# Scheduling of the last batch's output projection on the tensor engine over the final two attention chunks

A Trainium2 kernel in raw Bass, reviewed for correctness before it was run.

## The reference

~~~python
import numpy as np
import jax
import jax.numpy as jnp
def _softmax(x, axis=-1):
    return jax.nn.softmax(x, axis=axis)
def _gelu(x):
    return jax.nn.gelu(x, approximate=True)
def _silu(x):
    return jax.nn.silu(x)
def _sigmoid(x):
    return jax.nn.sigmoid(x)
def _layernorm(x, axis=-1, eps=1e-05):
    m = jnp.mean(x, axis=axis, keepdims=True)
    v = jnp.var(x, axis=axis, keepdims=True)
    return (x - m) / jnp.sqrt(v + eps)
def _scatter_add(tgt, idx, src, axis=0):
    return tgt.at[idx].add(src)
def _segment_sum(src, seg, n):
    return jax.ops.segment_sum(src, seg, n)
kernel_name = 'mk_seq_preln_d1_jaxref_r8_99ad74'
def setup_inputs(seed: int=0):
    np.random.seed(seed)
    _w = jnp.asarray
    def _L0_attn_setup():
        import jax, jax.numpy as jnp
        import numpy as np
        import math
        HIDDEN = 512
        NUM_HEADS = 32
        HEAD_DIM = HIDDEN // NUM_HEADS
        SCALE = 1.0 / HEAD_DIM
        def _alibi_slopes(n_heads: int) -> np.ndarray:
            cp2 = 2 ** math.floor(math.log2(n_heads))
            base = 2 ** (-2 ** (-(math.log2(cp2) - 3)))
            slopes = base ** np.arange(1, cp2 + 1, dtype=np.float32)
            if cp2 != n_heads:
                extra_base = 2 ** (-2 ** (-(math.log2(2 * cp2) - 3)))
                n_rem = min(cp2, n_heads - cp2)
                extra = extra_base ** np.arange(1, 1 + 2 * n_rem, 2, dtype=np.float32)
                slopes = np.concatenate([slopes, extra])
            return slopes.astype(np.float32)
        key = jax.random.key(seed)
        k1, k2, k3, k4, k5 = jax.random.split(key, 5)
        B, S = (2, 256)
        return {'hidden_states': jax.random.normal(k1, (B, S, HIDDEN), dtype=jnp.float32), 'w_attn': jax.random.normal(k2, (HIDDEN, 3 * HIDDEN), dtype=jnp.float32) * 0.02, 'b_attn': jnp.zeros((3 * HIDDEN,), dtype=jnp.float32), 'w_proj': jax.random.normal(k3, (HIDDEN, HIDDEN), dtype=jnp.float32) * 0.02, 'b_proj': jnp.zeros((HIDDEN,), dtype=jnp.float32)}
    _L0_attn_in = _L0_attn_setup()
    def _L0_ffn_setup():
        import jax, jax.numpy as jnp
        import numpy as np
        HIDDEN = 512
        INTER = 1376
        key = jax.random.key(seed)
        k0, k1, k2, k3 = jax.random.split(key, 4)
        scale_h = 1.0 / np.sqrt(HIDDEN)
        scale_i = 1.0 / np.sqrt(INTER)
        return {'x': jax.random.normal(k0, (4, 32, HIDDEN), dtype=jnp.float32), 'w_gate': jax.random.normal(k1, (INTER, HIDDEN), dtype=jnp.float32) * scale_h, 'w_up': jax.random.normal(k2, (INTER, HIDDEN), dtype=jnp.float32) * scale_h, 'w_down': jax.random.normal(k3, (HIDDEN, INTER), dtype=jnp.float32) * scale_i}
    _L0_ffn_in = _L0_ffn_setup()
    _d = {'L0_attn_hidden_states': _L0_attn_in['hidden_states'], 'L0_attn_w_attn': _L0_attn_in['w_attn'], 'L0_attn_b_attn': _L0_attn_in['b_attn'], 'L0_attn_w_proj': _L0_attn_in['w_proj'], 'L0_attn_b_proj': _L0_attn_in['b_proj'], 'L0_ffn_w_gate': _L0_ffn_in['w_gate'], 'L0_ffn_w_up': _L0_ffn_in['w_up'], 'L0_ffn_w_down': _L0_ffn_in['w_down']}
    _x0 = _d['L0_attn_hidden_states']
    _d['L0_attn_hidden_states'] = jax.random.normal(jax.random.fold_in(jax.random.key(seed), 1), (4, 512, 512), dtype=_x0.dtype)
    del _x0
    return _d
def reference(L0_attn_hidden_states, L0_attn_w_attn, L0_attn_b_attn, L0_attn_w_proj, L0_attn_b_proj, L0_ffn_w_gate, L0_ffn_w_up, L0_ffn_w_down):
    def _L0_attn_ref(hidden_states, w_attn, b_attn, w_proj, b_proj):
        import jax, jax.numpy as jnp
        import numpy as np
        import math
        HIDDEN = 512
        NUM_HEADS = 32
        HEAD_DIM = HIDDEN // NUM_HEADS
        SCALE = 1.0 / HEAD_DIM
        def _alibi_slopes(n_heads: int) -> np.ndarray:
            cp2 = 2 ** math.floor(math.log2(n_heads))
            base = 2 ** (-2 ** (-(math.log2(cp2) - 3)))
            slopes = base ** np.arange(1, cp2 + 1, dtype=np.float32)
            if cp2 != n_heads:
                extra_base = 2 ** (-2 ** (-(math.log2(2 * cp2) - 3)))
                n_rem = min(cp2, n_heads - cp2)
                extra = extra_base ** np.arange(1, 1 + 2 * n_rem, 2, dtype=np.float32)
                slopes = np.concatenate([slopes, extra])
            return slopes.astype(np.float32)
        B, S, _ = hidden_states.shape
        H, D = (NUM_HEADS, HEAD_DIM)
        qkv = hidden_states @ w_attn + b_attn
        q, k, v = jnp.split(qkv, 3, axis=-1)
        q = q.reshape(B, S, H, D)
        k = k.reshape(B, S, H, D)
        v = v.reshape(B, S, H, D)
        scores = jnp.einsum('bqhd,bkhd->bhqk', q, k) * SCALE
        slopes = jnp.asarray(_alibi_slopes(H))
        pos = jnp.arange(S)
        rel = pos[None, :] - pos[:, None]
        bias = slopes[:, None, None] * rel[None, :, :]
        causal = rel <= 0
        scores = jnp.where(causal[None, None], scores + bias[None], -jnp.inf)
        attn = jax.nn.softmax(scores, axis=-1)
        out = jnp.einsum('bhqk,bkhd->bqhd', attn, v).reshape(B, S, HIDDEN)
        return out @ w_proj + b_proj
    def _L0_ffn_ref(x, w_gate, w_up, w_down):
        import jax, jax.numpy as jnp
        import numpy as np
        HIDDEN = 512
        INTER = 1376
        gate = jax.nn.silu(jnp.einsum('bsh,ih->bsi', x, w_gate))
        up = jnp.einsum('bsh,ih->bsi', x, w_up)
        return jnp.einsum('bsi,hi->bsh', gate * up, w_down)
    x = L0_attn_hidden_states
    x = x + _L0_attn_ref(_layernorm(x, axis=-1), L0_attn_w_attn, L0_attn_b_attn, L0_attn_w_proj, L0_attn_b_proj)
    x = x + _L0_ffn_ref(_layernorm(x, axis=-1), L0_ffn_w_gate, L0_ffn_w_up, L0_ffn_w_down)
    return x
_drawn_inputs = setup_inputs
def setup_inputs(seed=0):
    import zlib
    import numpy as np
    out = dict(_drawn_inputs(seed))
    spreads = {'L0_attn_b_attn': (0.0, 0.1), 'L0_attn_b_proj': (0.0, 0.1)}
    factors = {}
    for name, (base, spread) in spreads.items():
        noise = np.random.default_rng([zlib.crc32(name.encode()), seed]).standard_normal(out[name].shape)
        drawn = base * np.exp(spread * noise) if base else spread * noise
        out[name] = jnp.asarray(drawn.astype(out[name].dtype))
    for name, factor in factors.items():
        out[name] = (out[name] * factor).astype(out[name].dtype)
    return out
~~~

## The kernel before

This version deadlocked:

~~~text
DeadlockException: Deadlock detected!
simulate(): machine quiescent with 26 timeline(s) still parked — deadlock:
  core 0 I-1298: parked on SemWait { wait: SyncWait { sync_type: semaphore, id: 151, ant_name: Some("exp_done"), wait_mode: sem_ge_imm, wait_value: Some(366), wait_reg: None }, receive_overhead_ns: 35 }
  core 0 I-1300: parked on DeviceAcquire { device: Engine { engine: Pool, component: WAIT_STAGE }, role: OTHER, parts: DeviceParts { mask: 65535, mode: 0 } }
  core 0 I-1302: parked on DeviceAcquire { device: Engine { engine: Pool, component: WAIT_STAGE }, role: OTHER, parts: DeviceParts { mask: 65535, mode: 0 } }
  core 0 I-1304: parked on DeviceAcquire { device: Engine { engine: Pool, component: WAIT_STAGE }, role: OTHER, parts: DeviceParts { mask: 65535, mode: 0 } }
  core 0 I-1306: parked on DeviceAcquire { device: Engine { engine: Pool, component: WAIT_STAGE }, role: OTHER, parts: DeviceParts { mask: 65535, mode: 0 } }
  core 0 I-1308: parked on DeviceAcquire { device: Engine { engine: Pool, component: WAIT_STAGE }, role: OTHER, parts: DeviceParts { mask: 65535, mode: 0 } }
  core 0 I-1310: parked on DeviceAcquire { device: Engine { engine: Pool, component: WAIT_STAGE }, role: OTHER, parts: DeviceParts { mask: 65535, mode: 0 } }
  core 0 I-1312: parked on DeviceAcquire { device: Engine { engine: Pool, component: WAIT_STAGE }, role: OTHER, parts: DeviceParts { mask: 65535, mode: 0 } }
[cut]
~~~

Parts that the change does not touch are left out, as marked.

~~~python
from contextlib import ExitStack
import numpy as np
import concourse.bass as bass
from concourse import mybir
F32 = mybir.dt.float32
F32R = mybir.dt.float32r
BF16 = mybir.dt.bfloat16
ACT = mybir.ActivationFunctionType
ALU = mybir.AluOpType
AX = mybir.AxisListType
P = 128
B, S, D = 4, 512, 512
H, HD = 32, 16
F = 1376
KT = D // P
TT = S // P
HG = P // HD
G = H // HG
NQ = H // 4
QG = NQ // G
SLOTS = 4
FT = (F + P - 1) // P
EPS = 1e-5
NEG = -1e30
Q_TERM = (0, 1, 2, 0, 1, 0)
K_TERM = (0, 0, 0, 1, 1, 2)
TERMS = len(Q_TERM)
ROW_X = TERMS * HD
K_MAX = ROW_X + 1
K_SUM = ROW_X + 5
FINE = 32
N_FINE = S // FINE - 1
K_EXP = K_SUM + N_FINE
T_TILES, S_TILES = ((0,), (1, 3), (2,)), ((3,), (2,), (0, 1))
WIDE = (512, 512, 256)
COL0 = (0, 512, 1024)
NBLK = sum(WIDE) // P
BM_AT, BM_N = (12, 8, 3), (4, 3, 3)
PT_RING = 6
VH = HD + 1
HEADS, CHUNKS, GROUPS = B * H, B * NQ, B * G
AHEAD = 8
CB = CHUNKS // B
MADE = ((("V", 2, 0), ("V", 3, 0)), (("Q", 3, 0), ("K", 3, 0)), (("P", 0, -1), ("P", 1, -1)), (("P", 2, -1), ("P", 3, -1)),
        (("Q", 0, 1), ("K", 0, 1)), (("Q", 1, 1), ("K", 1, 1)), (("V", 0, 1), ("V", 1, 1)), (("Q", 2, 1), ("K", 2, 1)))
MADE_BANK = ((5, 7), (5, 7), (7, 5), (5, 7), (5, 7), (5, 7), (5, 7), (5, 7))
TOKENS_AT = {2: ((0, 5), (1, 5)), 3: ((2, 7), (3, 7))}
def made(c):
    return [(kind, c // CB + off, i) for kind, i, off in MADE[c % CB] if 0 <= c // CB + off < B]
def tile_sequence():
    seq = [(("T", 0, k), (0, 1, 2, 7)[k]) for k in range(KT)]
    seq += [(("Q", 0, 0), 5), (("K", 0, 0), 7), (("V", 0, 0), 3), (("V", 0, 1), 4), (("Q", 0, 1), 5), (("K", 0, 1), 7),
            (("Q", 0, 2), 5), (("K", 0, 2), 7)]
    for c in range(CHUNKS):
        if c // CB + 1 <= B:
            seq += [(("T", c // CB + 1, k), bank) for k, bank in TOKENS_AT.get(c % CB, ())]
# ... lines 57 to 60 left out
SEQ = tile_sequence()
TILE_AT = {tile: n for n, (tile, _) in enumerate(SEQ)}
BY_ACT = "TQKV"
BY_DVE = "TQKP"
# ... lines 65 to 126 left out
def kernel_body(nc, x_d, wqkv_d, bqkv_d, wproj_d, bproj_d, wgu_d, wd_d, qx_d, kx_d, out_d):
    with ExitStack() as whole:
        bank = [whole.enter_context(nc.psum_tensor(f"bank{i}", [P, 512], F32)) for i in range(8)]
        ident = whole.enter_context(nc.sbuf_tensor("ident", [P, P], F32))
        minus_half = whole.enter_context(nc.sbuf_tensor("minus_half", [P, TT], F32))
        fT_hi = whole.enter_context(nc.sbuf_tensor("fT_hi", [P, KT, S], F32R))
        fT_lo = whole.enter_context(nc.sbuf_tensor("fT_lo", [P, KT, S], F32R))
        xt = whole.enter_context(nc.sbuf_tensor("xt", [P, TT, D], F32))
        wgu_early = [xt[:, 2 * i:2 * i + 2, :].rearrange("p c (k m) -> p c k m", k=KT) for i in range(2)]
        early_in = [whole.enter_context(nc.semaphore(f"early_in{i}")) for i in range(2)]
        x1_stored = [whole.enter_context(nc.semaphore(f"x1_stored{i}")) for i in range(2)]
        tokens_dram = nc.dram_tensor("tokens_dram", [B, TT, P, D], F32, kind="Internal").ap()
# ... lines 139 to 142 left out
def attention(nc, x_d, wqkv_d, bqkv_d, wproj_d, bproj_d, qx_d, kx_d, tokens_dram, bank, ident, minus_half, fT_hi, fT_lo,
              xt, wgu_d, wgu_early, early_in, x1_stored):
    x_v = x_d.rearrange("b (t p) d -> b t p d", p=P)
    stack_dram = nc.dram_tensor("stack_dram", [2, GROUPS, TERMS, P, S], BF16, kind="Internal").ap()
    slopes_dram = nc.dram_tensor("slopes_dram", [3, H, S], BF16, kind="Internal").ap()
    k_rows_dram = nc.dram_tensor("k_rows_dram", [K_EXP - ROW_X, S], BF16, kind="Internal").ap()
    q_rows_dram = nc.dram_tensor("q_rows_dram", [N_FINE, S], BF16, kind="Internal").ap()
    inv_dram = nc.dram_tensor("inv_dram", [GROUPS, HG, S], F32, kind="Internal").ap()
    pv_dram = nc.dram_tensor("pv_dram", [GROUPS, QG * P, S], F32, kind="Internal").ap()
    with ExitStack() as ctx:
        def sb(name, shape, dt=F32):
            return ctx.enter_context(nc.sbuf_tensor(name, shape, dt))
        def sem(name):
            return ctx.enter_context(nc.semaphore(name))
# ... lines 157 to 247 left out
        QU = 3 * 4
        STACK_INCS = 3 * 16
        HALVES = 2
        HS = S // HALVES
        PARTS_INCS = 3 * 16
        LAST = GROUPS - 1
# ... lines 254 to 279 left out
        def _(sp):
# ... lines 281 to 352 left out
            def load_residual(b, t):
                need(sp, x1_stored[t % 2], 16 * (2 * b + t // 2) if b < B - 1 or t < 2 else 0)
                if b == B - 1 and t >= 2:
                    sp.wait_ge(pv_done, CHUNKS - 1)
                sp.dma_start(xr(b, t), x_v[b, t]).then_inc(xr_in[t % 2], 16)
            def store_tokens(b, t):
# ... lines 359 to 368 left out
            store_parts("Q", 0, 2)
            for c in range(CHUNKS):
                b, cb = c // CB, c % CB
                if cb in (1, 3, 7) and loaded_at(c) is not None:
                    load_group(loaded_at(c))
                if c + 3 < CHUNKS and cb != 5:
                    load_stacks(c + 3)
                if cb == 3 and b > 0:
                    store_tokens(b - 1, 1)
                for kind, mb, i in made(c - 1)[1:]:
                    if kind == "K":
                        store_parts("K", mb, i)
                if c + 3 < CHUNKS and cb == 5:
                    load_stacks(c + 3)
                if c > 0:
# ... lines 384 to 407 left out
                if sums_of(c) is not None:
                    store_inverses(sums_of(c))
                if c == CHUNKS - 2:
                    load_residual(B - 1, 0)
                    load_residual(B - 1, 1)
                if c == CHUNKS - 1:
                    load_residual(B - 1, 2)
                    load_residual(B - 1, 3)
            store_pv(CHUNKS - 1)
            load_group(LAST)
            for t in range(TT):
                store_tokens(B - 1, t)
        @block.gpsimd
        def _(pool):
# ... lines 422 to 461 left out
            third_part("Q", 0, 2)
            for c in range(CHUNKS):
                b, cb = c // CB, c % CB
                for i in range(4):
# ... lines 466 to 480 left out
                    if b > 0 and (cb, i) == (4, 0):
                        add_bias(b - 1, 3)
                    if c == CHUNKS - 1 and i < 2:
                        add_bias(B - 1, i)
            add_bias(B - 1, 2)
            add_bias(B - 1, 3)
        @block.scalar
        def _(act):
# ... lines 489 to 562 left out
            second_part("Q", 0, 2)
            for c in range(CHUNKS):
                for i in range(4):
                    h = 4 * c + i
# ... lines 567 to 588 left out
                    if i == 2:
                        if c + 1 < CHUNKS:
                            place_maxima(c + 1)
                        for tile in made(c)[:1]:
                            read_tile(*tile)
            copy_pv(CHUNKS - 1)
            for i in range(HALVES):
                attention_hi(LAST, i)
        @block.vector
        def _(dve):
# ... lines 599 to 602 left out
                dve.wait_ge(w_split_v, first_steps[0])
            steps = [0]
            def step(ins):
                steps[0] += 1
                ins.then_inc(step_done, 1)
                dve.wait_ge(step_done, steps[0])
            for t in range(TT):
                dve.wait_ge(x_in[t], 16)
                last = statistics(dve, xt, stats, t)
            first_step(last)
            moments(dve, stats, mv, moments_ready)
            normalise(dve, xt, xt, mv, rstd, moments_ready, rstd_ready, 1).then_inc(normed, 1)
            dve.wait_ge(rows_in, 48)
            dve.tensor_copy(qx_sb, qx_raw).then_inc(rows_cast, 1)
            dve.tensor_copy(kx_sb, kx_raw).then_inc(rows_cast, 1)
            dve.tensor_copy(qm_sb, qm_raw).then_inc(rows_cast, 1)
            for k in range(2, KT):
                dve.wait_ge(w_hi_done, k + 1)
                first_step(dve.tensor_tensor(wqkv_lo[:, k, 0:2 * D], wqkv_raw[:, k, 0:2 * D],
                                             wqkv_hi[:, k, 0:2 * D].bitcast(F32), ALU.subtract))
            assert first_steps[0] == qk_split_count()
            def transposed_lo(b, k):
                dve.wait_ge(act_read, act_reads("T", b, k))
                dve.tensor_tensor(fT_lo[:, k, :], bank[tile_bank("T", b, k)][:, :], fT_hi[:, k, :].bitcast(F32),
                                  ALU.subtract).then_inc(dve_read, 1)
            def remainder(kind, b, g):
                c, n = "QK".index(kind), group_made(b, g)
                dve.wait_ge(act_read, act_reads(kind, b, g))
                need(dve, p3_done, 2 * n + c)
                dve.scalar_tensor_tensor(out=rest[:, :], in0=bank[tile_bank(kind, b, g)][:, :],
                                         scalar=bias_qkv[:, c * G + g:c * G + g + 1], in1=part[:, c, 0, :],
                                         op0=ALU.add, op1=ALU.subtract).then_inc(dve_read, 1)
            def add_projection(b, t):
                dve.wait_ge(tile_done, tiles_done("P", b, t))
                dve.wait_ge(xr_biased, b * TT + t + 1)
                dve.tensor_tensor(xr(b, t), bank[tile_bank("P", b, t)][:, :], xr(b, t), ALU.add).then_inc(dve_read, 1)
            def read_tile(kind, b, i):
                if kind in "QK":
                    remainder(kind, b, i)
                if kind == "P":
                    add_projection(b, i)
            def block_maxima(h, k):
                dve.wait_ge(s_done, 3 * h + k + 1)
                dve.tensor_reduce(bm[:, h % 4, BM_AT[k]:BM_AT[k] + BM_N[k]],
                                  bank[k][:, 0:BM_N[k] * P].rearrange("p (n q) -> p n q", q=P), AX.X,
                                  ALU.max).then_inc(s_maxed, 1)
            def row_maxima(c):
                dve.wait_ge(s_maxed, QU * (c + 1))
                step(dve.tensor_reduce(mx[:, :, :], bm[:, :, :].rearrange("p h (t n) -> p (h t) n", n=TT), AX.X, ALU.max))
                flat = mx[:, :, :].rearrange("p h t -> p (h t)")
                step(dve.tensor_scalar(mparts[:, 0, :], flat, -1.0, None, ALU.mult))
                dve.scalar_tensor_tensor(out=mparts[:, 1, :], in0=flat, scalar=-1.0, in1=mparts[:, 0, :],
                                         op0=ALU.mult, op1=ALU.subtract).then_inc(m_ready, 1)
            def copy_maxima(c):
                dve.wait_ge(m_done, c + 1)
                need(dve, m_placed[c % 2], c // 2 * 32)
                dve.tensor_copy(mt[:, c % 2, :], bank[6][0:2 * 4 * TT, 0:P // 2].bitcast(BF16)).then_inc(m_copied, 1)
            def invert_sums(q):
                dve.wait_ge(attn_in, GROUPS * 32)
                return dve.reciprocal(sums[:, q * P:(q + 1) * P], sums[:, q * P:(q + 1) * P])
            def divide(a, i):
                at = slice(i * HS, (i + 1) * HS)
                dve.wait_ge(attn_in, (a + 1) * 32)
                dve.tensor_tensor(attnT[:, at], attnT[:, at], sums[:, at], ALU.mult).then_inc(attn_ready, 1)
            def attention_lo(a, i):
                b, g = a // G, a % G
                at = slice(i * HS, (i + 1) * HS)
                dve.wait_ge(attn_hi, a * HALVES + i + 1)
                dve.scalar_tensor_tensor(out=aT_lo[:, g, at], in0=attnT[:, at],
                                         scalar=bias_qkv[:, 2 * G + g:2 * G + g + 1],
                                         in1=aT_hi[:, g, at].bitcast(F32),
                                         op0=ALU.add, op1=ALU.subtract).then_inc(attn_split, 1)
            def invert_row_sums(a):
                dve.wait_ge(row_sums_in, (a + 1) * 16)
                dve.reciprocal(row_sums[:, :], row_sums[:, :]).then_inc(inverted, 1)
            def token_statistics(b, t):
                dve.wait_ge(x_in[t], (b + 1) * 16)
                last = statistics(dve, xt, stats, t)
                if t == TT - 1:
                    step(last)
                    moments(dve, stats, mv, moments_ready)
            def normalise_tokens(b, t):
                dve.wait_ge(moments_ready, b + 1)
                dve.wait_ge(rstd_ready, b + 1)
                dve.tensor_scalar(xt[:, t, :], xt[:, t, :], mv[:, t, 0:1], rstd[:, t:t + 1], ALU.subtract,
                                  ALU.mult).then_inc(normed, 1)
            for k in range(KT):
                transposed_lo(0, k)
            dve.wait_ge(bias_in, 16)
            dve.wait_ge(w_hi_done, KT + 1)
            first_step(dve.tensor_tensor(wqkv_lo[:, :, 2 * D:3 * D], wqkv_raw[:, :, 2 * D:3 * D],
                                         wqkv_hi[:, :, 2 * D:3 * D].bitcast(F32), ALU.subtract))
            assert first_steps[0] == v_split_count()
            remainder("Q", 0, 0)
            remainder("K", 0, 0)
            dve.wait_ge(w_hi_done, KT + 2)
            first_step(dve.tensor_tensor(wproj_lo[:, :, :], wproj_raw[:, :, :], wproj_hi[:, :, :].bitcast(F32), ALU.subtract))
            remainder("Q", 0, 1)
            remainder("K", 0, 1)
            for h in range(AHEAD):
                for k in range(3):
                    block_maxima(h, k)
                if h % 4 == 3:
                    row_maxima(h // 4)
                if h == 5:
                    remainder("Q", 0, 2)
                    copy_maxima(0)
            for c in range(CHUNKS):
                for i in range(4):
                    ahead = 4 * c + i + AHEAD
                    def scored(k):
                        if ahead < HEADS:
                            block_maxima(ahead, k)
                    scored(0)
                    if i == 1:
                        for kind, b, t in made(c - 1)[1:]:
                            if (kind, t) == ("P", 3):
                                add_projection(b, t)
                    if i == 2 and c + 1 < CHUNKS:
                        copy_maxima(c + 1)
                    if i == 3:
                        for tile in made(c)[:1]:
                            read_tile(*tile)
                    scored(1)
                    if i == 0:
                        for tile in made(c - 1)[1:]:
                            if (tile[0], tile[2]) != ("P", 3):
                                read_tile(*tile)
                    if i in (1, 2) and divided_at(c) is not None:
                        divide(divided_at(c), i - 1)
                    if i == 3 and divided_at(c) is not None:
                        attention_lo(divided_at(c), 0)
                    scored(2)
                    if tokens_at(c, i) is not None:
                        transposed_lo(*tokens_at(c, i))
                    if i == 3 and c + 2 < CHUNKS:
                        row_maxima(c + 2)
                    if i == 3 and divided_at(c) is not None:
                        attention_lo(divided_at(c), 1)
                    if i == 3 and sums_of(c) is not None:
                        invert_row_sums(sums_of(c))
                    if statistics_at(c) is not None:
                        token_statistics(statistics_at(c), i)
                    if normalised_at(c) is not None:
                        normalise_tokens(normalised_at(c), i)
            invert_sums(0)
            step(invert_sums(1))
            divide(LAST, 0)
            invert_sums(2)
            attention_lo(LAST, 0)
            step(invert_sums(3))
            divide(LAST, 1)
            attention_lo(LAST, 1)
            for t in range(TT):
                add_projection(B - 1, t)
        @block.tensor
        def _(pe):
            pe.wait_ge(masks_made, 3)
            def free(*tile):
                before = before_in_bank(*tile)
                if before is not None:
                    if before[0] in BY_ACT:
                        pe.wait_ge(act_read, act_reads(*before))
                    if before[0] in BY_DVE:
                        pe.wait_ge(dve_read, dve_reads(*before))
                return bank[tile_bank(*tile)]
            def transpose_tokens(b, k):
                pe.wait_ge(normed, TT * b + 1)
                out = free("T", b, k)
                for t in range(TT):
                    last = pe.transpose(out[:, t * P:(t + 1) * P], xt[:, t, k * P:(k + 1) * P], ident[:, :])
                last.then_inc(tile_done, 1)
            def project(kind, b, i, lo=0, hi=3 * KT):
                out = free(kind, b, i) if lo == 0 else bank[tile_bank(kind, b, i)]
                if lo == 0 and kind in "QKV":
                    pe.wait_ge(dve_read, dve_reads("T", b, KT - 1))
                if lo == 0 and (kind, b) == ("P", B - 1):
                    pe.wait_ge(s_maxed, 3 * HEADS)
                for p in range(lo, hi):
                    k, n = p // 3, p % 3
                    if kind == "P":
                        if n == 0:
                            pe.wait_ge(attn_split, (b * G + k) * HALVES + i * P // HS + 1)
                        at = slice(i * P, (i + 1) * P)
                        a, w = ((aT_hi, wproj_hi), (aT_hi, wproj_lo), (aT_lo, wproj_hi))[n]
                        last = pe.matmul(out[:, :], a[:, k, at], w[:, k, :], start=(p == 0), stop=(p == 3 * KT - 1))
                    elif kind == "V":
                        at = slice(i * P, (i + 1) * P)
                        a, w = ((fT_hi, wqkv_hi), (fT_hi, wqkv_lo), (fT_lo, wqkv_hi))[n]
                        last = pe.matmul(out[:, :], a[:, k, at], w[:, k, 2 * D:3 * D], start=(p == 0),
                                         stop=(p == 3 * KT - 1))
                    else:
                        at = "QK".index(kind) * D + i * P
                        w, a = ((wqkv_hi, fT_hi), (wqkv_hi, fT_lo), (wqkv_lo, fT_hi))[n]
                        last = pe.matmul(out[:, :], w[:, k, at:at + P], a[:, k, :], start=(p == 0),
                                         stop=(p == 3 * KT - 1))
                if hi == 3 * KT:
                    last.then_inc(tile_done, 1)
            def between(c, lo, hi):
                tiles = made(c)
                if c == CHUNKS - 2:
                    for p in range(lo // 3, (hi + 2) // 3):
                        if lo <= 3 * p < hi:
                            t, k = p // 2, p % 2
                            project("P", B - 1, t, 3 * k, 3 * k + 3)
                elif tiles:
                    if lo < 3 * KT:
                        project(*tiles[0], lo, min(hi, 3 * KT))
                    if hi > 3 * KT:
                        project(*tiles[1], max(lo - 3 * KT, 0), hi - 3 * KT)
            def scores(h, k):
                if h >= HEADS:
                    return
                c, s = h // 4, h // 4 % SLOTS
                if h == 0 and k == 0:
                    pe.wait_ge(k_rows_in, 32)
                    pe.wait_ge(dve_read, dve_reads("T", 0, KT - 1))
                if h % 4 == 0 and k == 0:
                    pe.wait_ge(stacked[s], (c // SLOTS + 1) * STACK_INCS)
                need(pe, s_maxed, 3 * h + k - 2)
                at = 0
                for t in S_TILES[k]:
                    n = (t + 1) * P
                    pe.matmul(bank[k][:, at:at + n], q_st[0:K_MAX, s, h % 4, t * P:(t + 1) * P],
                              k_st[0:K_MAX, s, h % 4, 0:n], start=True, stop=False)
                    last = pe.matmul(bank[k][:, at + n - P:at + n], identb[:, :], mask_qk[:, :],
                                     start=False, stop=True)
                    at += n
                last.then_inc(s_done, 1)
            def transpose_maxima(c):
                need(pe, pv_copied, c - 1)
                pe.wait_ge(m_ready, c + 1)
                pe.transpose(bank[6][0:2 * 4 * TT, 0:P // 2].bitcast(BF16),
                             mparts[:, :, :].rearrange("p a n -> p (a n)"), identb[:, :]).then_inc(m_done, 1)
            def shifted_scores(h, k):
                c, s = h // 4, h // 4 % SLOTS
                if h == 0 and k == 0:
                    pe.wait_ge(act_read, act_reads("V", 0, 1))
                if h % 4 == 0 and k == 0:
                    pe.wait_ge(m_placed[c % 2], (c // 2 + 1) * 32)
                u = 3 * h + k
                need(pe, exp_done, u - 1)
                at = 0
                for t in T_TILES[k]:
                    n = S - t * P
                    last = pe.matmul(bank[3 + u % 2][:, at:at + n], k_st[0:K_EXP, s, h % 4, t * P:(t + 1) * P],
                                     q_st[0:K_EXP, s, h % 4, t * P:S], start=True, stop=True)
                    at += n
                last.then_inc(t_done, 1)
            def weigh_values(c, tiles):
                b = c // CB
                for t in tiles:
                    if t == 0:
                        pe.wait_ge(masked, 8 * c + 7)
                        pe.wait_ge(act_read, act_reads("V", b, TT - 1))
                        pe.wait_ge(m_copied, min(c + 2, CHUNKS))
                    if t == 1:
                        pe.wait_ge(masked, 8 * c + 8)
                    at = (0, 4 * P, 8 * P, 7 * P)[t]
                    n = S - t * P
                    for j in range(4):
                        v = (4 * c + j) % H * VH
                        last = pe.matmul(bank[6][32 * j:32 * j + 32, t * P:S], v_nat[:, b % 2, t, v:v + 2 * HD],
                                         pt[:, (4 * c + j) % PT_RING, at:at + n], start=(t == 0), stop=(t == 2))
                    if t == 2:
                        last.then_inc(pv_done, 1)
            for k in range(KT):
                transpose_tokens(0, k)
            pe.wait_ge(w_split, 2)
            pe.wait_ge(w_split_v, qk_split_count())
            project("Q", 0, 0)
            project("K", 0, 0)
            pe.wait_ge(w_split_v, v_split_count())
            project("V", 0, 0)
            project("V", 0, 1)
            project("Q", 0, 1)
            project("K", 0, 1)
            for h in range(AHEAD):
                for k in range(3):
                    scores(h, k)
                    at = 9 * (h % 4) // 3 + k
                    project("QK"[h // 4], 0, 2, at, at + 1)
                if h == 5:
                    transpose_maxima(0)
            for c in range(CHUNKS):
                for i in range(4):
                    h = 4 * c + i
                    if i == 0 and tokens_at(c, 0) is not None:
                        transpose_tokens(*tokens_at(c, 0))
                    for k in range(3):
                        shifted_scores(h, k)
                        scores(h + AHEAD, k)
                        if i > 0:
                            between(c, 8 * (i - 1) + 3 * k, 8 * (i - 1) + min(3 * k + 3, 8))
                        if i == 0 and c > 0:
                            if k == 1:
                                weigh_values(c - 1, (0,))
                            if k == 2:
                                weigh_values(c - 1, (1, 3, 2))
                        if (i, k) == (1, 0) and tokens_at(c, 1) is not None:
                            transpose_tokens(*tokens_at(c, 1))
                    if i == 1 and c + 1 < CHUNKS:
                        transpose_maxima(c + 1)
            weigh_values(CHUNKS - 1, (0, 1, 3, 2))
            for k in range(2, KT):
                for t in range(TT):
                    project("P", B - 1, t, 3 * k, 3 * k + 3)
def qk_split_count():
    return 1 + KT - 2
def v_split_count():
    return qk_split_count() + 1
def exact_product(pe, out, operands, start=True, stop=True):
    passes = [p for a_hi, a_lo, b_hi, b_lo in operands for p in ((a_hi, b_hi), (a_hi, b_lo), (a_lo, b_hi))]
    for i, (a, c) in enumerate(passes):
        last = pe.matmul(out[:, :], a, c, start=(start and i == 0), stop=(stop and i == len(passes) - 1))
    return last
def ffn(nc, tokens_dram, wgu_d, wd_d, out_d, bank, ident, minus_half, hT_hi, hT_lo, wgu_early, early_in, x1_stored):
    out_v = out_d.rearrange("b (t p) d -> b t p d", p=P)
    RAW = 3
    T_BANK = (6, 7, 4, 5)
    with ExitStack() as ctx:
        def sb(name, shape, dt=F32):
            return ctx.enter_context(nc.sbuf_tensor(name, shape, dt))
        def sem(name):
            return ctx.enter_context(nc.semaphore(name))
        wgu_hi = sb("wgu_hi", [P, FT, 2, KT, P], F32R)
        wgu_lo = sb("wgu_lo", [P, FT, 2, KT, P], F32R)
        wd_hi = sb("wd_hi", [P, FT, D], F32R)
        wd_lo = sb("wd_lo", [P, FT, D], F32R)
        wgu_raw = wgu_early + [sb(f"wgu_raw{i}", [P, 2, KT, P])[:, :, :, :] for i in range(2, RAW)]
        wd_raw = sb("wd_raw", [P, RAW, D])
        hn = sb("hn", [P, TT, D])
        x1 = sb("x1", [P, TT, D])
        stats = sb("stats2", [P, TT, 6])
        mv = sb("mv2", [P, TT, 2])
        rstd = sb("rstd2", [P, TT])
        silu = sb("silu", [P, 2, S])
        gu = sb("gu", [P, 2, S])
        gu_hi = sb("gu_hi", [P, 2, S], F32R)
        gu_lo = sb("gu_lo", [P, 2, S], F32R)
        wgu_in = early_in + [sem(f"wgu_in{i}") for i in range(2, RAW)]
        wd_in = [sem(f"wd_in{i}") for i in range(RAW)]
        w_hi_done = sem("w_hi_done2")
        w_lo_done = sem("w_lo_done2")
        hn_in = [sem(f"hn_in{t}") for t in range(TT)]
        x1_in = sem("x1_in")
        stats_made = sem("stats_made2")
        apart = {e: sem(f"apart2_{e}") for e in ("sp", "pool", "dve")}
        moments_ready = sem("moments_ready2")
        var_ready = sem("var_ready2")
        rstd_ready = sem("rstd_ready2")
        normed = sem("normed2")
        t_done = sem("t_done2")
        hi_done = sem("hi_done")
        lo_done = sem("lo_done")
        gate_done = sem("gate_done")
        up_done = sem("up_done")
        silu_done = sem("silu_done")
        gu_done = sem("gu_done")
        gu_hi_done = sem("gu_hi_done")
        gu_lo_done = sem("gu_lo_done")
        down_done = sem("down_done")
        sum_done = sem("sum_done")
        out_ready = sem("out_ready")
        out_stored = sem("out_stored")
        block = ctx.enter_context(nc.Block())
        @block.sync
        def _(sp):
            for s in hn_in:
                sp.sem_inc(s, 16)
            sp.sem_inc(out_stored, TT * 16)
            def load_weights(f):
                if f >= RAW:
                    sp.wait_ge(w_lo_done, 3 * (f - RAW + 1))
                if f >= 2:
                    sp.dma_start(wgu_raw[f % RAW][:, :, :, :], wgu_d[f]).then_inc(wgu_in[f % RAW], 16)
                sp.dma_start(wd_raw[:, f % RAW, :], wd_d[f]).then_inc(wd_in[f % RAW], 16)
            def run_block(b):
                wait_apart(sp, apart["sp"], t_done, (b + 1) * KT)
                for t in range(TT):
                    sp.dma_start(hn[:, t, :], tokens_dram[(b + 1) % B, t]).then_inc(hn_in[t], 16)
                wait_apart(sp, apart["sp"], out_stored, rounds(b, TT * 16, 0))
                for t in range(TT):
                    sp.dma_start(x1[:, t, :], tokens_dram[b, t]).then_inc(x1_in, 16)
                if isinstance(b, int):
                    for f in range(RAW, FT):
                        load_weights(f)
                for t in range(TT):
                    wait_apart(sp, apart["sp"], out_ready, rounds(b, TT, t + 1))
                    sp.dma_start(out_v[b, t], x1[:, t, :]).then_inc(out_stored, 16)
            for s in x1_stored:
                sp.wait_ge(s, B * TT // 2 * 16)
            for f in range(RAW):
                load_weights(f)
            run_block(0)
            with sp.Fori(1, B) as b:
                run_block(b)
            sp.wait_ge(out_stored, rounds(B, TT * 16, 0))
            for t in range(TT):
                sp.wait_ge(hn_in[t], 16 * (B + 1))
        @block.gpsimd
        def _(pool):
            pool.sem_inc(var_ready, 1)
            pool.sem_inc(rstd_ready, 1)
            with pool.Fori(0, B) as b:
# ... lines 1008 to 1146 left out
def kernel(**inputs):
# ... lines 1148 to 1167 left out
    args = [nc.dram_tensor(n, a.shape, mybir.dt.from_np(a.dtype), kind="ExternalInput").ap() for n, a in arrays.items()]
    out = nc.dram_tensor("out", (B, S, D), F32, kind="ExternalOutput").ap()
# ... lines 1170 to 1172 left out
~~~

## The change

The last batch has no next batch whose projections could fill the tensor engine between score matmuls. The last two chunks therefore carry part of that batch's own output projection. Chunk 30 issues the contraction slice of group 12 for all four token tiles and chunk 31 issues the slice of group 13, one pass at a time in the usual gaps. The slices of groups 14 and 15 stay after the loop, so each slice is asked for only after its attention group is due.

~~~diff
--- before.py
+++ after.py
@@ -799,13 +799,12 @@
                 if hi == 3 * KT:
                     last.then_inc(tile_done, 1)
             def between(c, lo, hi):
                 tiles = made(c)
-                if c == CHUNKS - 2:
-                    for p in range(lo // 3, (hi + 2) // 3):
-                        if lo <= 3 * p < hi:
-                            t, k = p // 2, p % 2
-                            project("P", B - 1, t, 3 * k, 3 * k + 3)
+                if c >= CHUNKS - 2:
+                    k = c - (CHUNKS - 2)
+                    for p in range(lo, min(hi, 3 * TT)):
+                        project("P", B - 1, p // 3, 3 * k + p % 3, 3 * k + p % 3 + 1)
                 elif tiles:
                     if lo < 3 * KT:
                         project(*tiles[0], lo, min(hi, 3 * KT))
                     if hi > 3 * KT:
~~~

## The check

The check is the build for the chip, then a run in the instruction-level simulator with its race detector on. The run must end, and the outputs must be finite and agree with the reference within bounds. The ways it can end:

A. it passes
B. a data race: two accesses to the same memory (SBUF, PSUM or DRAM) that nothing orders, a PSUM bank conflict among them
C. a semaphore race: a wait that different increments can meet, or an increment or clear that is not ordered with a wait and can change what the wait sees
D. deadlock or hang: instructions wait on each other for ever, whether the build finds the cycle, the simulator stops, or the run times out
E. NaN or inf turns up in an output or on the way
F. wrong values: finite, but they differ from the reference by more than the check allows
G. a read of memory that was never written or still holds another tile's data, or an access out of bounds
H. the build refuses the kernel: no space, an operand or instruction that the hardware rules do not allow, or a check of the builder such as low-precision accumulation
I. the chip stops the program with an error

## The review, before the run

Constants: CHUNKS = 32, GROUPS = 16, TT = KT = 4. Group a covers chunks 2a and 2a+1. Batch 3 is chunks 24 to 31 and groups 12 to 15.

**Index coverage.** The calls to `between` cover [0,24) in pieces: [0,3), [3,6), [6,8), [8,11), [11,14), and so on. `range(lo, min(hi, 3 * TT))` yields each p in 0..11 once and is empty from lo = 14. In chunk 30, k = 0 and passes 0, 1, 2 run for t = 0..3. In chunk 31, k = 1 and passes 3, 4, 5 run. The tail runs 6..8 and 9..11. Every tile gets 12 passes once, in order, with `start` only at pass 0 and `stop` at 11. `made(30)` and `made(31)` are empty, so nothing is displaced.

**Old hang.** Pool was parked on `exp_done` 366, the last unit of head 121 (chunk 30, i = 1). The old code asked for k = 1 at (30, 1, 1), which needs `attn_split` 27, group 13. If group 13 is divided in chunk 30, DVE first meets `copy_maxima(31)` at i = 2. That waits for PE's `transpose_maxima(31)` at the end of i = 1. This closes a cycle and fits the dump.

**When groups are ready.** `divided_at` is hidden, but its neighbours bound it. After its loop DVE divides only LAST, so group 14 must be divided in chunk 31; its row sums arrive in chunk 30. DVE divides at most one group per chunk, so group 13 falls in chunk 29 or 30. Group 12 belongs to chunk 28.

**New waits.** Chunk 30 needs 25 and 26 (group 12), which are long past. Chunk 31 needs 27 at (i = 1, k = 0) and 28 at (i = 1, k = 2). DVE posts both by (30, i = 3), before `invert_row_sums`. Its inputs are the group load, `copy_maxima(31)`, and ACT's high half. These depend on PE no later than chunk 30 or the start of chunk 31, so no back edge appears.

**PSUM.** Pass 0 takes `free(...)` and `pe.wait_ge(s_maxed, 3 * HEADS)`. DVE reaches 384 at (29, i = 3), and scores for heads beyond 127 are skipped. The score banks are therefore quiet. Banks 3, 4 and 6 stay with shifted scores and values. The bank list for the last P tiles is hidden, but the tail's k-outer loop already requires four separate banks, and no other tile is made in chunks 30 or 31. Four open accumulations in different banks do not clear each other's written bits, as the Trainium skill's PSUM page describes.

**Operands.** `attention_lo` waits for `attn_hi` and then increments `attn_split`, so the PE wait covers both halves of `aT`. Passes n = 1, 2 follow n = 0 in PE order. No later batch overwrites slices 0 and 1.

**Counts.** `tile_done` is incremented only when `hi == 3 * KT`, in the tail, for t = 0..3 in order. `add_projection` sees the same counts as before.

**Other engines at the end.** Pool's `add_bias(B - 1, 0)` may wait for SP's residual load, which follows DVE (30, 3). Nothing there needs PE (31, 1). SP waits for `pv_done` 31, which PE posts at (31, 0).

**Numerics.** The split products and their order within each tile are unchanged. No uninitialised reads or new shapes appear.

**Least trusted place.** The tail after chunk 30 was not reached by the previous run. `load_residual(B - 1, 2)` skips the `x1_stored` wait and shares `xr_in[0]` with tile 0. Its visible guard, `pv_done` 31, does not show that Pool has already consumed tile 0's increment. A detector might object. The edit does not touch this code, and it looks like older tail work that ran before. The hidden `divided_at` and ACT's placement of `attention_hi` are the second concern.

Chances: A 79%, B 4%, C 6%, D 7%, E 0.5%, F 1.5%, G 1%, H 0.7%, I 0.3%.

Forecast: A

## The result

The version failed with a semaphore race.

~~~text
SemaphoreRace: SP (I-662) increments semaphore 125:xr_in0 from 112 to 128 and is not ordered after Pool (I-1312)'s wait for it >= 112, which can be met by SP (I-652) (incremented it to 112) and also by this update: on hardware the wait may pass after either.
~~~

## The repair

A later version passed the same check. Against the failing version:

~~~diff
--- before.py
+++ after.py
@@ -348,18 +348,19 @@
                         sp.wait_ge(pv_stored[i], (a + 1) * 16)
                     sums_src = rows[:, HD:HD + 1, :].broadcast_to([HG, HD, S])
                 need(sp, attn_split, a * HALVES)
                 sp.dma_start(sums[:, :], sums_src).then_inc(attn_in, 16)
                 sp.dma_start(attnT[:, :], rows[:, 0:HD, :]).then_inc(attn_in, 16)
             def load_residual(b, t):
                 need(sp, x1_stored[t % 2], 16 * (2 * b + t // 2) if b < B - 1 or t < 2 else 0)
                 if b == B - 1 and t >= 2:
                     sp.wait_ge(pv_done, CHUNKS - 1)
+                    sp.wait_ge(xr_biased, b * TT + t - 1)
                 sp.dma_start(xr(b, t), x_v[b, t]).then_inc(xr_in[t % 2], 16)
             def store_tokens(b, t):
                 sp.wait_ge(dve_read, dve_reads("P", b, t))
                 sp.dma_start(tokens_dram[b, t], xr(b, t)).then_inc(x1_stored[t % 2], 16)
             store_parts("Q", 0, 0)
             store_parts("K", 0, 0)
             for c in range(QG):
                 load_stacks(c)
             load_tokens(1)
~~~

## Why

The reported semaphore, `xr_in0`, is fed by `sp.dma_start(xr(b, t), x_v[b, t]).then_inc(xr_in[t % 2], 16)`. Tiles 0 and 2 of every batch share it. Counted over four batches in order, tile (3, 0) is the seventh load on it and raises it from 96 to 112. Tile (3, 2) is the eighth and raises it from 112 to 128. So I-652 is the load of (3, 0), I-662 is the load of (3, 2), and Pool's wait for 112 is the one that guards tile (3, 0) in `add_bias(B - 1, 0)`.

The wait is unambiguous if the eighth increment cannot begin until Pool has passed it. For most loads this holds through the `x1_stored` wait in `load_residual`. The earlier tile was stored, the store waited for `dve_read`, DVE had waited for `xr_biased`, and that count comes from Pool after its own wait. For the last batch's tiles 2 and 3 the same line passes 0 to `need`, so that chain is gone. The replacement is `sp.wait_ge(pv_done, CHUNKS - 1)`.

That replacement does not reach Pool's wait:

- `pv_done` becomes 31 in `weigh_values(30, ...)`, which PE issues in chunk 31 at i = 0.
- That call asks Pool only for `masked` 8·30 + 8 = 248, the last of chunk 30's eight counts.
- Pool calls `add_bias(B - 1, 0)` in its chunk 31 (`if c == CHUNKS - 1 and i < 2:`), after that increment.

SP can therefore issue the load of (3, 2) while Pool has yet to pass its wait for 112. This is what the message states.

The edit to `between` did not create this. The SP and Pool lines concerned are untouched by the diff. In the deadlocked version `exp_done` never reached 366, while the first shifted unit of chunk 31, u = 372, needs 371. PE could not reach the `pv_done` 31 increment, so SP could not issue the second load. Removing the hang let the run reach an old fault.

The repair adds `sp.wait_ge(xr_biased, b * TT + t - 1)` for these two tiles: 13 for t = 2 and 14 for t = 3. DVE's `dve.wait_ge(xr_biased, b * TT + t + 1)` shows that 13 means tile (3, 0) has been biased and 14 means tile (3, 1) has. Pool counts a tile only after passing that tile's load wait, so each later increment now follows the earlier wait on the same semaphore. This is a cure, since a real ordering replaces a missing one. For t = 3 it closes the same gap on `xr_in[1]`, which the message does not name.

The new wait closes no cycle: tile (3, 0) is loaded in SP's chunk 30, and Pool biases it in chunk 31 without needing tile (3, 2). The later version passed with only this line added to the failing version, so the rearranged projection passed unchanged.

The bodies of `add_bias` and `xr` and the lines that raise `masked` are left out. That `xr_biased` rises once per tile is read from DVE's use of it; that Pool raises it after its load wait is inferred, and agrees with the repair's pass. That Pool raises `masked` eight times a chunk is read from the waits in `weigh_values`. That `xr(3, 2)` has storage apart from `xr(3, 0)` is inferred from the skipped store wait.

## On a chip

Harm is possible but depends on timing. The Trainium skill's page "DMA: Bandwidth & Descriptors" says that when two DMAs in flight share a semaphore, the second one's early engine completions can fill the first one's count, and that stale data was observed this way. Here Pool could then add the bias to tile (3, 0) before it had fully landed, since no line shown makes SP wait for the first load before issuing the second; no chip run is shown.

## The review in hindsight

The review found the place and wrote down the cause: `pv_done` 31 "does not show that Pool has already consumed tile 0's increment". It gave C 6% and forecast A.

The step that went wrong came next: "it looks like older tail work that ran before". Nothing shown supported that, and it sat badly with the first sentence of the same paragraph, that the tail was not reached by the previous run. With `exp_done` stuck below 366, PE could not reach the increment that lets SP issue the second load, so no run shown had exercised the pair.

The doubt was also left without numbers. The load of (3, 0) ends at 112 and that of (3, 2) at 128. `weigh_values(30, ...)` waits for `masked` 248, chunk 30's total, while `add_bias(B - 1, 0)` stands in Pool's chunk 31. Those visible lines show that the guard stops short of the wait. The "Other engines at the end" paragraph looked at the same pair only for a cycle, not for ordering on the shared semaphore.

The analysis of the edit itself held: the later version passed with that code unchanged.

## What to carry to other kernels

When a change removes a deadlock, review the code after the old stopping point as if it were new, even where the diff does not touch it, because the stopped run did not test it. When two DMAs share a semaphore and a consumer waits for the earlier value, check that the later DMA is not issued until the consumer has passed that wait or the issuing engine is ordered after the earlier DMA's completion. A special case that skips a buffer-reuse wait, as for the last tiles of a loop, can also drop the only ordering on the semaphore. Test the replacement guard by counting how far into the consumer's program it reaches.
